# A change to a kernel

A Trainium2 kernel in raw Bass. Each change is traced through the code before it is run; then its result is given, and at the end why.

## The inputs

From the reference program:

~~~python
kernel_name = 'mk_cond_resid_d4_seqx_r8_3bb197'
~~~

The reference program's inputs, by name, type and shape:

~~~text
x: float32 [32, 32, 512]
itok_B_3_7: int32 [32]
itok_B_0_15: int32 [32]
itok_B_0_2: int32 [32]
itok_Bx16_0_63: int32 [32, 16]
itok_B_207_1644: int32 [32]
L0_cond_A: float32 [8, 512, 16]
L0_cond_B: float32 [8, 16, 512]
L1_cond_weight: float32 [16, 512, 512]
L2_cond_W: float32 [512, 512]
L2_cond_lora_A: float32 [5, 512, 32]
L2_cond_lora_B_w: float32 [512, 32]
L3_cond_Wq: float32 [4096, 512]
L3_cond_Wk: float32 [1024, 512]
L3_cond_Wv: float32 [1024, 512]
L3_cond_Wo: float32 [512, 4096]
L3_cond_q_norm_w: float32 [128]
L3_cond_k_norm_w: float32 [128]
L3_cond_k_cache: float32 [64, 32, 8, 128]
L3_cond_v_cache: float32 [64, 32, 8, 128]
~~~

## The kernel

This version passes the check below. Parts that the changes do not touch are left out, as marked.

~~~python
from contextlib import ExitStack
import concourse.bass as bass
from concourse import mybir
F32 = mybir.dt.float32
F32R = mybir.dt.float32r
BF16 = mybir.dt.bfloat16
F16 = mybir.dt.float16
I32 = mybir.dt.int32
I16 = mybir.dt.int16
ALU = mybir.AluOpType
ACT = mybir.ActivationFunctionType
ds = bass.ds
P = 128
B, S, DM = 32, 32, 512
T = B * S
KC = DM // P
TC = T // 512
TT = T // P
BPT = P // S
BPC = 512 // S
HD = 128
HQ, HK = 32, 8
REP = HQ // HK
HALVES = 2
KVH = HK // HALVES
QH = HQ // HALVES
PAGES, PSIZE, NPP = 64, 32, 16
L = NPP * PSIZE
KEYS = L + S
KPAD = 640
KCH = KPAD // P
VCH = L // P
SLOTS = KVH + QH
BLK = 6
OBLK = 4
NBLK = BLK + OBLK
# ... lines 37 to 44 stand in the diff
EPS = 1e-6
SCALE = HD ** -0.5
NEG = -1e30
# ... lines 48 to 55 left out
C_N = C_FREQ + HD // 2
def build(nc, a, out):
    with ExitStack() as ctx:
# ... lines 59 to 62 left out
        x_t = sb("x_t", [P, KC, T])
        x_hi = sb("x_hi", [P, KC, T], F32R)
        x_lo = sb("x_lo", [P, KC, T], F32R)
        rope_c = sb("rope_c", [P, 2, TT, HD])
        rope_s = sb("rope_s", [P, 2, TT, HD])
# ... lines 68 to 70 left out
        len_b = sb("len_b", [P, B + 1])
        v_rows = sb("v_rows", [P, HALVES, B, VCH], I16)
        k_rows = sb("k_rows", [P, HALVES, B, PPP], I16)
        v_idx = sb("v_idx", [P, 2, VCH], I32)
        k_idx = sb("k_idx", [P, 2, PPP], I32)
        ids_row = sb("ids_row", [1, B], I32)
        pages_row = sb("pages_row", [1, B, NPP], I32)
        stat = sb("stat", [P, 2, 6, 4])
        SQ, VAR, INV, Y0, NT, RSTD = range(6)
# ... lines 80 to 82 left out
        at = [-(-nc.sbuf_base // 32) * 32]
        def place(name, shape, dt=F32, p=P):
            t = nc.alloc_sbuf_tensor_at(name, [p] + shape, dt, offset=at[0])
            size = mybir.dt.size(dt)
            for n in shape:
                size *= n
            at[0] += -(-size // 32) * 32
            return t
        store_at = at[0]
        qk = place("qk", [B, SLOTS, S])
        region = at[0]
        at[0] = store_at
        ids0 = place("ids0", [B], I32)
        ids2 = place("ids2", [B], I32)
        mask0 = place("mask0", [B])
        mask2 = place("mask2", [B])
        mask24 = place("mask24", [B])
        lens = place("lens", [B], I32)
        len_tok = place("len_tok", [TT], I32)
        pos = place("pos", [TT])
        bt_v = place("bt_v", [B, VCH], I32)
        bt_k = place("bt_k", [B, PPP], I32)
        norm_w = place("norm_w", [2, HD])
        iota_f = place("iota_f", [L])
        ang = place("ang", [TT, HD // 2])
        cyc = place("cyc", [TT, HD // 2])
        turns = place("turns", [TT, HD // 2])
        sin_t = place("sin_t", [TT, HD // 2])
        sin_h = place("sin_h", [TT, HD // 2])
        cos_t = place("cos_t", [TT, HD // 2])
        at[0] = region
        w_exp = place("w_exp", [4, KC, DM])
# ... lines 115 to 117 left out
        w2a = place("w2a", [KC, N2 * R2])
        w2b = place("w2b", [DM])
        low = place("low", [T])
# ... lines 121 to 128 stand in the diff
        r_out = place("r_out", [2, 512])
        b_sq = place("b_sq", [512])
        at[0] = work
# ... lines 132 to 145 stand in the diff
        w0_in, w2_in = sem("w0_in"), sem("w2_in")
        exp_in = [sem(f"exp_in{s}") for s in range(4)]
        w_in_done = sem("w_in_done")
        q_in = [sem(f"q_in{p}") for p in range(2)]
# ... lines 150 to 161 left out
        l1_done, l1_added = sem("l1_done"), sem("l1_added")
        l2_low_done, l2_low_masked, l2_done, l2_added = (
            sem("l2_low_done"), sem("l2_low_masked"), sem("l2_done"), sem("l2_added"))
        x_hi_ready, x_lo_ready = sem("x_hi_ready"), sem("x_lo_ready")
        w_hi_done, w_lo_done = sem("w_hi_done"), sem("w_lo_done")
        proj_done, sq_done, var_done, inv_done, y0_done = (
            sem("proj_done"), sem("sq_done"), sem("var_done"), sem("inv_done"), sem("y0_done"))
        newton, rstd_done, roped, summed, rn_done = (
            sem("newton"), sem("rstd_done"), sem("roped"), sem("summed"), sem("rn_done"))
        qk_turned, qk_stored, v_copied = sem("qk_turned"), sem("qk_stored"), sem("v_copied")
        v_padded, idx_copied, mask_done = sem("v_padded"), sem("idx_copied"), sem("mask_done")
        s_done, max_done, exp_done, p_turned = (
            sem("s_done"), sem("max_done"), sem("exp_done"), sem("p_turned"))
        pt_a, pt_b, pv_done, inv_l, o_norm, o_turned, o_stored = (
            sem("pt_a"), sem("pt_b"), sem("pv_done"), sem("inv_l"), sem("o_norm"),
# ... lines 177 to 186 stand in the diff
            for p in range(2):
                eng.wait_ge(v_stored[p], 64 * g + 64)
        def settle(eng):
            eng.sem_inc(settled, 1)
        @block.sync
        def _(sp):
            sp.dma_start(ids_row[:], a["ids1"].unsqueeze(0)).then_inc(ids_in, 16)
            sp.dma_start(x_t[:, :, chunk(0)], a["x_t"][:, :, chunk(0)]).then_inc(x_in[0], 16)
            sp.dma_start(w0b[:], a["l0_b"]).then_inc(w0_in, 16)
            sp.dma_start(w0a[:], a["l0_a"]).then_inc(w0_in, 16)
            sp.dma_start(x_t[:, :, chunk(1)], a["x_t"][:, :, chunk(1)]).then_inc(x_in[1], 16)
            sp.wait_ge(ids_in, 16)
            def load_expert(b, s):
                e = sp.value_load(ids_row[0:1, ds(b, 1)], min_val=0, max_val=15)
                if not isinstance(b, int):
                    sp.wait_ge(l1_done, b - 3)
                sp.dma_start(w_exp[:, s], a["l1_w"][ds(e, 1)].rearrange("e p k n -> p (e k) n")
                             ).then_inc(exp_in[s], 16)
            for s in range(4):
                load_expert(s, s)
            sp.dma_start(w2[:], a["l2_w"]).then_inc(w2_in, 16)
            sp.dma_start(w2a[:], a["l2_a"]).then_inc(w2_in, 16)
            for r in range(P // R2):
                sp.dma_start(w2b[R2 * r:R2 * (r + 1)], a["l2_b"]).then_inc(w2_in, 16)
            with sp.Fori(1, B // 4) as i:
                for s in range(4):
# ... lines 213 to 255 stand in the diff
                    load_block(NBLK * g + j)
            for c in range(TC):
                for oc in range(KC):
                    sp.wait_ge(d_added, ADD_AHEAD + 8 * (HALVES - 1) + KC * c + oc + 1)
                    sp.dma_start(out[:, oc, chunk(c)], x_t[:, oc, chunk(c)]).then_inc(out_stored, 16)
# ... lines 261 to 270 stand in the diff
            def qk_tile(g, j, t, first, par):
                m = 8 * j + t
                pool.wait_ge(roped, QKT * g + m + 1)
                c4 = r_cos[:, t % 2].rearrange("p (h d) -> p h d", h=4)
                s4 = r_sin[:, t % 2].rearrange("p (h d) -> p h d", h=4)
                half = HD // 2
# ... lines 277 to 297 stand in the diff
                n = B * g + b
                row = k_rows[:, :].rearrange("p g b c -> p (g b) c")
                nc.gpsimd.tensor_copy(k_idx[:, p], row[:, ds(n, 1)]).then_inc(idx_copied, 1)
                pool.wait_ge(idx_copied, 2 * n + 1)
# ... lines 302 to 308 stand in the diff
                row = v_rows[:, :].rearrange("p g b c -> p (g b) c")
                nc.gpsimd.tensor_copy(v_idx[:, p], row[:, ds(n, 1)]).then_inc(idx_copied, 1)
                pool.wait_ge(idx_copied, 2 * n + 2)
# ... lines 312 to 341 stand in the diff
            act.dma_start(ids0[:], a["ids0"].partition_broadcast(P)).then_inc(const_in, 16)
            act.dma_start(ids2[:], a["ids2"].partition_broadcast(P)).then_inc(const_in, 16)
            act.dma_start(lens[:], a["lens"].partition_broadcast(P)).then_inc(setup_in, 16)
            for q in range(4):
                rows = slice(32 * q, 32 * (q + 1))
                act.dma_start(len_tok[rows], a["lens_q"][q].partition_broadcast(S)).then_inc(setup_in, 16)
# ... lines 348 to 355 left out
            nc.scalar.activation(sin_h[:], ang[:], ACT.Sin, scale=0.5).then_inc(sin_ready, 1)
            for c in range(TC):
                for kc in range(KC):
# ... lines 359 to 365 stand in the diff
            def store_qk(g, m, j, t):
                act.wait_ge(qk_turned, QKT * g + m + 1)
                nc.scalar.copy(
                    qk[:, BPT * t:BPT * (t + 1), ds(4 * j, 4), :],
                    ps[:, 4 + t % 2].rearrange("p (h b s) -> p b h s", h=4, b=BPT)
                ).then_inc(qk_stored, 1)
            def qk_tile(g, j, t, first, par):
                m = 8 * j + t
                act.wait_ge(proj_done, 48 * g + m + 1)
                if not (first and t == 0):
                    act.wait_ge(sq_done, QKT * g + m)
                for h in range(4):
                    ins = nc.scalar.activation(b_sq[:, tile(h)], ps[:, t % 4, tile(h)], ACT.Square,
                                               accum_out=stat[:, t % 2, SQ, h:h + 1])
                ins.then_inc(sq_done, 1)
                act.wait_ge(inv_done, QKT * g + m + 1)
                if not (first and t < 2):
                    act.wait_ge(rstd_done, QKT * g + m - 1)
                nc.scalar.activation(stat[:, t % 2, Y0], stat[:, t % 2, INV], ACT.Sqrt).then_inc(y0_done, 1)
                if t >= 2:
# ... lines 386 to 393 stand in the diff
                    act.wait_ge(p_turned, UNITS * g + s - 1)
                nc.scalar.activation(pr[:, c % 2, 0:KEYS], sm[:, c % 2], ACT.Exp,
                                     bias=sm_min[:, c % 2:c % 2 + 1], scale=-1.0,
                                     accum_out=row_sum[:, c % 2:c % 2 + 1]).then_inc(exp_done, 1)
            def copy_pt(g, s, c):
# ... lines 399 to 401 left out
                nc.scalar.copy(pt[:, c % 2, PTA * P:KPAD], ps[:, 5, 0:KPAD - PTA * P]).then_inc(pt_b, 1)
            def store_o(g, b, s):
                act.wait_ge(o_turned, UNITS * g + s + 1)
                nc.scalar.copy(qk[:, ds(b, 1), KVH:SLOTS, :].rearrange("p b h t -> p (b h t)"),
                               ps[:, 7, :]).then_inc(o_stored, 1)
            def unit_step(g, i, e, c):
# ... lines 408 to 420 stand in the diff
                with act.Fori(0, 2) as i:
                    for e in range(2):
                        for t in range(TT):
                            qk_tile(g, 2 * i + (1 + e), t, False, 1 - e)
                for t in range(TT):
                    if t < 2:
                        store_qk(g, QKT - 2 + t, 4, 6 + t)
                        act.wait_ge(summed, QKT * g + QKT - 1 + t)
                    else:
# ... lines 430 to 436 stand in the diff
                    for e in range(8):
                        unit_step(g, i, e, 8 + e)
                for e in range(3):
                    unit_step(g, UNITS // 8, e, UNITS + e)
                act.wait_ge(o_stored, B * g + B)
# ... lines 442 to 448 stand in the diff
                                k = 4 * e + 2 * c + pair
                                act.wait_ge(d_done, 16 * g + 8 * i + k + D_AHEAD - 1)
                                nc.scalar.copy(
                                    o_hi[:, pair].rearrange("p h (b t) -> p b h t", t=S),
                                    qk[:, 16 * c:16 * (c + 1), ds(8 * i + (KVH + 4 * e + 2 * pair), 2), :]
                                ).then_inc(o_hi_ready, 1)
        @block.vector
        def _(dve):
# ... lines 457 to 462 stand in the diff
                ins.then_inc(setup, 1)
                dve.wait_ge(setup, steps[0])
# ... lines 465 to 468 left out
            nc.vector.tensor_scalar(mask2[:], ids2[:], col(C_P32), 0.5, ALU.is_equal, ALU.mult)
            nc.vector.tensor_scalar(mask24[:], ids2[:], 4.0, 0.5, ALU.is_equal,
                                    ALU.mult).then_inc(masks_ready, 1)
            dve.wait_ge(masks_ready, 1)
            def per_seq(ap, n=16):
                return ap.unsqueeze(2).to_broadcast([ap.shape[0], n, S])
            def seqs(ap):
                return ap.rearrange("p (b t) -> p b t", t=S)
            for c in range(TC):
                dve.wait_ge(l0_low_done, c + 1)
                nc.vector.tensor_tensor(seqs(low[:, chunk(c)]), seqs(ps[:, c]),
                                        per_seq(mask0[:, 16 * c:16 * c + 16]),
                                        ALU.mult).then_inc(l0_low_masked, 1)
            def add_to_x(bank, oc, c, done):
                nc.vector.tensor_tensor(x_t[:, oc, chunk(c)], x_t[:, oc, chunk(c)], ps[:, bank],
                                        ALU.add).then_inc(done, 1)
            for c in range(TC):
                for oc in range(KC):
                    dve.wait_ge(l0_done, KC * c + oc + 1)
                    add_to_x((2 + KC * c + oc) % 8, oc, c, l0_added)
            dve.wait_ge(setup_in, 16 * 14)
            nc.vector.tensor_scalar(pos[:], len_tok[:], col(C_M32), None, ALU.add).then_inc(setup, 1)
            steps[0] += 1
            nc.vector.tensor_copy(len_b[:, 0:B], lens[:])
            nc.vector.memset(len_b[:, B:B + 1], 0.0)
            nc.vector.tensor_copy(iota16[:], iota_f[:])
            nc.vector.tensor_scalar(v_rows[:, 0], bt_v[:], float(PSIZE), col(C_M32), ALU.mult, ALU.add)
            nc.vector.tensor_scalar(k_rows[:, 0], bt_k[:], float(P), col(C_P), ALU.mult, ALU.add)
            dve.wait_ge(setup, 1)
            link(nc.vector.tensor_tensor(
                ang[:], pos[:].unsqueeze(2).to_broadcast([P, TT, HD // 2]),
                consts[:, C_FREQ:C_N].unsqueeze(1).to_broadcast([P, TT, HD // 2]), ALU.mult))
            nc.vector.tensor_scalar(v_rows[:, 1], v_rows[:, 0], float(PAGES * PSIZE), None, ALU.add)
            nc.vector.tensor_scalar(k_rows[:, 1], k_rows[:, 0], float(PAGES * P), None, ALU.add)
            link(nc.vector.tensor_scalar(cyc[:], ang[:], 1.0 / TWO_PI, ROUND, ALU.mult, ALU.add))
            link(nc.vector.tensor_scalar(turns[:], cyc[:], ROUND, None, ALU.subtract))
# ... lines 505 to 515 stand in the diff
                                        per_seq(mask2[:, 16 * c:16 * c + 16]), ALU.mult)
                dve.wait_ge(l2_low_done, 2 * c + 2)
                nc.vector.tensor_tensor(seqs(low4[:, chunk(c)]), seqs(ps[0:R2, 5]),
                                        per_seq(mask24[0:R2, 16 * c:16 * c + 16]),
                                        ALU.mult).then_inc(l2_low_masked, 1)
                dve.wait_ge(l2_done, c + 1)
                for oc in range(KC):
                    add_to_x(oc, oc, c, l2_added)
                for kc in range(KC):
                    dve.wait_ge(x_hi_ready, KC * c + kc + 1)
                    nc.vector.tensor_tensor(x_lo[:, kc, chunk(c)], x_t[:, kc, chunk(c)],
                                            x_hi[:, kc, chunk(c)].bitcast(F32),
                                            ALU.subtract).then_inc(x_lo_ready, 1)
            def rope_tables():
                dve.wait_ge(sin_ready, 1)
                link(nc.vector.tensor_tensor(cos_t[:], sin_h[:], sin_h[:], ALU.mult))
                link(nc.vector.tensor_scalar(cos_t[:], cos_t[:], -2.0, 1.0, ALU.mult, ALU.add))
                half = HD // 2
                for n in range(2):
                    for h in range(2):
                        cols = slice(half * h, half * (h + 1))
                        w = norm_w[:, n, cols].unsqueeze(1).to_broadcast([P, TT, half])
                        nc.vector.tensor_tensor(rope_c[:, n, :, cols], cos_t[:], w, ALU.mult)
# ... lines 539 to 547 stand in the diff
            def heads(ap):
                return ap.rearrange("p (h d) -> p h d", h=4)
            def scale_tile(g, m, t, first):
                dve.wait_ge(summed, QKT * g + m + 1)
                dve.wait_ge(rstd_done, QKT * g + m + 1)
                if not (first and t < 2):
                    dve.wait_ge(qk_turned, QKT * g + m - 1)
                p = t % 2
# ... lines 556 to 561 stand in the diff
                dve.wait_ge(sq_done, QKT * g + m + 1)
                nc.vector.tensor_scalar(stat[:, p, VAR], stat[:, p, SQ], 1.0 / HD, EPS,
                                        ALU.mult, ALU.add).then_inc(var_done, 1)
                dve.wait_ge(var_done, QKT * g + m + 1)
                nc.vector.reciprocal(stat[:, p, INV], stat[:, p, VAR]).then_inc(inv_done, 1)
                if not (first and t < 2):
                    dve.wait_ge(rn_done, QKT * g + m - 1)
                for dst, tab in ((r_cos, rope_c), (r_sin, rope_s)):
# ... lines 570 to 575 stand in the diff
                if not first:
                    dve.wait_ge(max_done, UNITS * g + 4 * b - 4)
                nc.vector.tensor_scalar(mask[:, p, 0:L], iota16[:], len_b[:, ds(b, 1)], NEG,
                                        ALU.is_ge, ALU.mult).then_inc(mask_done, 1)
            def unit_step(g, i, e, c):
# ... lines 581 to 587 left out
                if c < UNITS:
                    b = 2 * i + e // 4
                    if e % 4 == 0:
                        dve.wait_ge(mask_done, (B + 1) * g + b + 1)
# ... lines 592 to 598 stand in the diff
                        batch_mask(g, b + 1, 1 - e // 4, c < 4)
                if 2 <= c < UNITS + 2:
# ... lines 601 to 604 left out
                    nc.vector.tensor_scalar(o_sb[:, p], ps[:, 6, 0:P], row_inv[:, p:p + 1], None,
                                            ALU.mult).then_inc(o_norm, 1)
                if 1 <= c <= UNITS:
# ... lines 608 to 610 left out
                    nc.vector.tensor_copy(pt[:, 1 - p, 0:PTA * P], ps[:, 4, 0:PTA * P]).then_inc(pt_a, 1)
            with dve.Fori(0, HALVES) as g:
                for t in range(TT):
                    qk_tile(g, 0, t, True, 0)
                with dve.Fori(0, 2) as i:
                    for e in range(2):
# ... lines 617 to 623 stand in the diff
                batch_mask(g, 0, 0, True)
                for c in range(8):
                    unit_step(g, 0, c, c)
                with dve.Fori(1, UNITS // 8) as i:
# ... lines 628 to 631 left out
                with dve.Fori(0, 2) as i:
                    for e in range(2):
                        for c in range(TC):
                            for pair in range(2):
                                dve.wait_ge(o_hi_ready, 16 * g + 8 * i + 4 * e + 2 * c + pair + 1)
                                nc.vector.tensor_tensor(
                                    o_lo[:, pair].rearrange("p h (b t) -> p b h t", t=S),
                                    qk[:, 16 * c:16 * (c + 1), ds(8 * i + (KVH + 4 * e + 2 * pair), 2), :],
                                    o_hi[:, pair].bitcast(F32).rearrange("p h (b t) -> p b h t", t=S),
                                    ALU.subtract).then_inc(o_lo_ready, 1)
                dve.wait_ge(d_done, 16 * g + 16 + D_AHEAD)
                for c in range(TC):
                    for oc in range(KC):
                        add_to_x(KC * c + oc, oc, c, d_added)
        @block.tensor
        def _(pe):
            def mm(o, lhsT, rhs, start, stop):
                return nc.tensor.matmul(o, lhsT, rhs, start=start, stop=stop)
            pe.wait_ge(w0_in, 32)
            for c in range(TC):
                pe.wait_ge(x_in[c], 16)
                for kc in range(KC):
                    ins = mm(ps[:, c], w0b[:, kc], x_t[:, kc, chunk(c)], kc == 0, kc == KC - 1)
                ins.then_inc(l0_low_done, 1)
            for c in range(TC):
                pe.wait_ge(l0_low_masked, TC if c else 1)
# ... lines 658 to 681 stand in the diff
                else:
                    pe.wait_ge(l2_added, KC)
                for n, (cols, o) in enumerate(((slice(0, P), ps[:, 4]), (slice(P, N2 * R2), ps[0:R2, 5]))):
                    for kc in range(KC):
                        ins = mm(o, w2a[:, kc, cols], x_t[:, kc, chunk(c)], kc == 0, kc == KC - 1)
                    ins.then_inc(l2_low_done, 1)
                for oc in range(KC):
                    for kc in range(KC):
                        mm(ps[:, oc], w2[:, kc, tile(oc)], x_t[:, kc, chunk(c)], kc == 0, False)
                pe.wait_ge(l2_low_masked, c + 1)
                for oc in range(KC):
                    mm(ps[:, oc], w2b[:, tile(oc)], low[:, chunk(c)], False, False)
                    ins = mm(ps[:, oc], w2b[0:R2, tile(oc)], low4[:, chunk(c)], False, True)
                ins.then_inc(l2_done, 1)
            pe.wait_ge(x_lo_ready, TC * KC)
            def project(t, par):
                for kc in range(KC):
                    for n, (x, w) in enumerate(((x_hi, w_hi), (x_hi, w_lo), (x_lo, w_hi))):
                        ins = mm(ps[:, t % 4], x[:, kc, tile(t)], w[par][:, chunk(kc)],
                                 kc == 0 and n == 0, kc == KC - 1 and n == 2)
                ins.then_inc(proj_done, 1)
            def turn_qk(g, m, t, first):
                pe.wait_ge(rn_done, QKT * g + m + 1)
                if not (first and t < 2):
                    pe.wait_ge(qk_stored, QKT * g + m - 1)
                for h in range(4):
# ... lines 708 to 714 stand in the diff
                        pe.wait_ge(roped, QKT * g + m - 3)
                    project(t, par)
                    if t >= 2:
                        turn_qk(g, m - 2, t - 2, first)
                    elif not first:
                        turn_qk(g, m - 2, t + 6, False)
# ... lines 721 to 734 stand in the diff
                pe.wait_ge(pt_b, UNITS * g + s + 1)
                if k == 0:
                    pe.wait_ge(v_in[b2], 16 * VCH * nth_v[0] + 16 * VCH)
                    pe.wait_ge(vn_in[b2], 16 * nth_v[0] + 16)
# ... lines 739 to 745 stand in the diff
                pe.wait_ge(o_norm, UNITS * g + s + 1)
                if e % 4 == 0 and c >= 4:
                    pe.wait_ge(o_stored, B * g + b)
                nc.tensor.transpose(ps[:, 7, tile(e % 4)], o_sb[:, c % 2], ident).then_inc(o_turned, 1)
            def turn_p(g, s, c):
# ... lines 751 to 754 left out
                for ch in range(KCH):
                    o = ps[:, 4, tile(ch)] if ch < PTA else ps[:, 5, tile(ch - PTA)]
                    ins = nc.tensor.transpose(o, pr[:, c % 2, tile(ch)], ident)
                ins.then_inc(p_turned, 1)
            nth, nth_v = [0], [0]
            def unit_step(g, i, e, c):
                s = 8 * i + e
                nth[0] = 16 * g + i
# ... lines 763 to 771 left out
            with pe.Fori(0, HALVES) as g:
                pe.wait_ge(d_added, 8 * g + ADD_AHEAD)
                block_of(g, 0, 0, True)
# ... lines 775 to 781 stand in the diff
                    else:
                        pe.wait_ge(v_copied, 8 * g + t - 3)
                    project(t, 1)
                    if t < 2:
                        turn_qk(g, QKT - 2 + t, 6 + t, False)
                for c in range(8):
                    unit_step(g, 0, c, c)
                with pe.Fori(1, UNITS // 8) as i:
                    for e in range(8):
                        unit_step(g, i, e, 8 + e)
                for e in range(3):
# ... lines 793 to 799 stand in the diff
                            for h in range(2):
                                for oc in range(KC):
                                    cols = slice(512 * (2 * pair + h) + P * oc, 512 * (2 * pair + h) + P * (oc + 1))
                                    for n, (w, o) in enumerate(((w_hi, o_hi), (w_hi, o_lo), (w_lo, o_hi))):
                                        ins = mm(ps[:, KC * c + oc], w[par][:, cols], o[:, pair, h],
                                                 q == 0 and pair == 0 and h == 0 and n == 0,
                                                 q == OBLK - 1 and pair == 1 and h == 1 and n == 2)
                            ins.then_inc(d_done, 1)
def kernel(x, itok_B_3_7, itok_B_0_15, itok_B_0_2, itok_Bx16_0_63, itok_B_207_1644,
# ... lines 809 to 817 left out
    def blocks(w, g, n):
        w = np.asarray(w)[g * n * 512:(g + 1) * n * 512]
        return [fold(w[512 * j:512 * (j + 1)]).reshape(P, BW) for j in range(n)]
    wo = np.asarray(L3_cond_Wo).reshape(DM, HALVES, OBLK, 4, HD).transpose(1, 2, 4, 3, 0)
    l3_w = []
    for g in range(HALVES):
        l3_w += blocks(L3_cond_Wk, g, 1) + blocks(L3_cond_Wq, g, OBLK) + blocks(L3_cond_Wv, g, 1)
        l3_w += [wo[g, j].reshape(P, BW) for j in range(OBLK)]
    kc = np.asarray(L3_cond_k_cache).reshape(PAGES, PSIZE, HALVES, KVH, HD).transpose(2, 0, 4, 3, 1)
    kc = np.ascontiguousarray(kc)
    vc = np.asarray(L3_cond_v_cache).reshape(PAGES, PSIZE, HALVES, KVH * HD).transpose(2, 0, 1, 3)
# ... lines 829 to 831 left out
    const[:, C_P16], const[:, C_P32], const[:, C_M32], const[:, C_P] = rows // R0, rows // R2, rows % S, rows
    const[:, C_FREQ:] = 1.0 / 10000.0 ** (np.arange(0, HD, 2) / HD)
# ... lines 834 to 858 left out
    a["v_new"] = nc.dram_tensor("v_new_dram", [HALVES * B, S, KVH * HD], F32, kind="Internal").ap()
# ... lines 860 to 864 left out
~~~

## The check

Each version is built for the chip and then run in the instruction-level simulator with its race detector on. The run must end, and the outputs must be finite and agree with the reference within bounds. A version can fail by a data race, a semaphore race, a deadlock, NaN or inf, wrong values, a read of memory that it has not written, or a refusal by the build. The simulator fills memory that was never written with NaN and refuses most reads of bytes that still belong to an earlier tile. The race detector takes semaphore waits and drains, with what follows from them, as order. Queue order serves between TensorE's matmuls and transposes, except in the row-tile case below; on another engine it does not order a compute instruction's write after an earlier compute instruction's read, whatever the distance. It also counts as data races, when nothing orders them, two engines on one PSUM bank and 32-partition quadrant, reads included; two matmuls from different row tiles of one tiling mode into one bank and quadrant; and two Pool instructions in which different Q7 cores both read or both write the same 16 partitions, the cores being counted from each operand's start partition. A wait on an engine's compute instruction covers its earlier compute instructions. Most reads of SBUF or PSUM bytes last written under another tensor's name are refused, padding included.

## Change 1, to the kernel above

~~~diff
--- before.py
+++ after.py
@@ -37,8 +37,10 @@
 BW = KC * 512
 QKT = 5 * TT
 UNITS = B * KVH
-SPP = 12
+SPP = 13
 PPP = NPP - SPP
+PIECES = 8
+PW = BW // PIECES
 PTA = 3
 R0, N0 = 16, 8
 R2, N2 = 32, 5
@@ -121,8 +123,9 @@
         low4 = place("low4", [T], p=R2)
         at[0] = region
         w_in = place("w_in", [BW])
-        w_hi = place("w_hi", [BW], F32R), place("w_hi1", [BW], F32R)
-        w_lo = place("w_lo", [BW], F32R), place("w_lo1", [BW], F32R)
+        w_hi0, w_lo0 = place("w_hi0", [BW], F32R), place("w_lo0", [BW], F32R)
+        w_hi1, w_lo1 = place("w_hi1", [BW], F32R), place("w_lo1", [BW], F32R)
+        w_hi, w_lo = (w_hi0, w_hi1), (w_lo0, w_lo1)
         work = at[0]
         r_cos = place("r_cos", [2, 512])
         r_sin = place("r_sin", [2, 512])
@@ -132,14 +135,21 @@
         o_hi = place("o_hi", [2, 2, 512], F32R)
         o_lo = place("o_lo", [2, 2, 512], F32R)
         at[0] = region
-        k_buf = place("k_buf", [2, NPP, KVH, S])
-        v_buf = place("v_buf", [2, KCH, KVH * HD])
-        qk_st = place("qk_st", [2, SLOTS, S])
-        sm = place("sm", [2, KEYS])
-        pr = place("pr", [2, KPAD])
-        pt = place("pt", [2, KPAD])
-        o_sb = place("o_sb", [2, P])
-        mask = place("mask", [2, KEYS], BF16)
+        k_buf, v_buf, qk_st = [None] * 2, [None] * 2, [None] * 2
+        for p in range(2):
+            k_buf[p] = place(f"k_buf{p}", [NPP + 1, KVH, S])
+            v_buf[p] = place(f"v_buf{p}", [KCH, KVH * HD])
+            qk_st[p] = place(f"qk_st{p}", [QH, S])
+            if p == 0:
+                assert at[0] <= region + 3 * 4 * BW
+                sm = place("sm", [2, KEYS])
+                pr = place("pr", [2, KPAD])
+                pt = place("pt", [2, KPAD])
+                o_sb = place("o_sb", [2, P])
+                mask = place("mask", [2, KEYS], BF16)
+                assert at[0] <= work
+        KA = NPP // 2 + 1
+        SC = 512 - KA * S
         ps = ctx.enter_context(nc.psum_tensor("ps", [P, 8, 512], F32))
         ids_in, const_in, setup_in = sem("ids_in"), sem("const_in"), sem("setup_in")
         x_in = [sem(f"x_in{c}") for c in range(TC)]
@@ -177,10 +187,15 @@
             sem("o_turned"), sem("o_stored"))
         o_hi_ready, o_lo_ready, d_done, d_added = (
             sem("o_hi_ready"), sem("o_lo_ready"), sem("d_done"), sem("d_added"))
-        D_AHEAD, ADD_AHEAD, LO_AHEAD = 8, 8, 4
+        L1_AHEAD = 8
+        D_AHEAD, ADD_AHEAD, LO_AHEAD = 8, 8, PIECES
         block = ctx.enter_context(nc.Block())
         def chunk(c):
             return slice(512 * c, 512 * (c + 1))
+        def piece(q):
+            return slice(PW * q, PW * (q + 1))
+        def pieces_at(t):
+            return [t - 2] if 2 <= t < 6 else [2 * t - 8, 2 * t - 7] if t >= 6 else []
         def tile(t):
             return slice(P * t, P * (t + 1))
         def b_done(eng, g):
@@ -213,43 +228,60 @@
                     load_expert(4 * i + s, s)
             sp.wait_ge(l1_done, B)
             def load_block(n):
-                sp.wait_ge(w_lo_done, 4 * n + LO_AHEAD)
+                sp.wait_ge(w_lo_done, PIECES * n + LO_AHEAD)
                 sp.dma_start(w_in[:], a["l3_w"][ds(n, 1)].rearrange("n p w -> p (n w)")
                              ).then_inc(w_in_done, 16)
-            def load_batch(g, b, p, first):
-                settle(sp)
+            def load_keys(g, b, p, free=None):
                 pages = nc.values_load_multi_w_load_instructions(
                     pages_row[0:1, ds(b, 1), 0:SPP], engines=[mybir.EngineType.SP], min_val=0,
                     max_val=PAGES - 1, skip_runtime_bounds_check_because="ids of cache pages")[1]
-                if not first:
-                    sp.wait_ge(s_done, UNITS * g + 4 * b - 4)
-                sp.dma_start(qk_st[:, p], qk[:, ds(b, 1)].rearrange("p b h t -> p (b h) t")
+                if free is not None:
+                    sp.wait_ge(s_done, free)
+                sp.dma_start(qk_st[p][:], qk[:, ds(b, 1), KVH:SLOTS].rearrange("p b h t -> p (b h) t")
+                             ).then_inc(q_in[p], 16)
+                sp.dma_start(k_buf[p][:, NPP], qk[:, ds(b, 1), 0:KVH].rearrange("p b h t -> p (b h) t")
                              ).then_inc(q_in[p], 16)
                 for j in range(SPP):
                     sp.dma_start(
-                        k_buf[:, p, j],
+                        k_buf[p][:, j],
                         a["k_t"][ds(PAGES * g + pages[j], 1)].rearrange("n p h t -> p (n h) t")
                     ).then_inc(k_in[p], 16)
+            def load_values(g, b, p, first):
                 if first:
-                    sp.wait_ge(v_padded, 2 * g + 2)
+                    sp.wait_ge(v_padded, 2 * g + (p + 1))
+                    settle(sp)
+                    b_done(sp, g)
                 else:
                     sp.wait_ge(pv_done, UNITS * g + 4 * b - 4)
-                sp.dma_start(v_buf[0:S, p, VCH], a["v_new"][ds(B * g + b, 1)].rearrange("n t w -> (n t) w")
+                settle(sp)
+                sp.dma_start(v_buf[p][0:S, VCH], a["v_new"][ds(B * g + b, 1)].rearrange("n t w -> (n t) w")
                              ).then_inc(vn_in[p], 16)
             with sp.Fori(0, HALVES) as g:
                 with sp.Fori(0, BLK) as j:
                     load_block(NBLK * g + j)
-                for t in range(TT):
+                def store_v(t):
                     sp.wait_ge(v_copied, 8 * g + (t + 1))
+                    settle(sp)
                     sp.dma_start(
                         a["v_new"][ds(B * g + BPT * t, BPT)].rearrange("n t w -> (n t) w"),
                         r_sin[:, t % 2]).then_inc(v_stored[t % 2], 16)
-                b_done(sp, g)
-                for b in range(2):
-                    load_batch(g, b, b, True)
+                sp.wait_ge(proj_done, 48 * g + QKT)
+                sp.wait_ge(w_lo_done, PIECES * (NBLK * g + BLK) + LO_AHEAD)
+                sp.wait_ge(qk_stored, QKT * g + QKT)
+                for t in range(2):
+                    store_v(t)
+                load_keys(g, 0, 0)
+                for t in range(2, TT):
+                    store_v(t)
+                load_values(g, 0, 0, True)
+                load_keys(g, 1, 1)
+                load_values(g, 1, 1, True)
                 with sp.Fori(1, B // 2) as i:
                     for p in range(2):
-                        load_batch(g, 2 * i + p, p, False)
+                        b = 2 * i + p
+                        settle(sp)
+                        load_keys(g, b, p, free=UNITS * g + 4 * b - 4)
+                        load_values(g, b, p, False)
                 sp.wait_ge(o_stored, B * g + B)
                 settle(sp)
                 with sp.Fori(BLK, NBLK) as j:
@@ -261,10 +293,10 @@
             sp.wait_ge(out_stored, 16 * TC * KC)
         @block.gpsimd
         def _(pool):
-            def split_low(g, j, part):
+            def split_low(j, part):
                 n, par = j
-                cols = chunk(part)
-                pool.wait_ge(w_hi_done, 4 * n + (part + 1))
+                cols = piece(part)
+                pool.wait_ge(w_hi_done, PIECES * n + (part + 1))
                 nc.gpsimd.tensor_tensor(w_lo[par][:, cols], w_in[:, cols],
                                         w_hi[par][:, cols].bitcast(F32),
                                         ALU.subtract).then_inc(w_lo_done, 1)
@@ -277,21 +309,8 @@
                 nc.gpsimd.tensor_tensor(c4[:, :, 0:half], c4[:, :, 0:half], s4[:, :, half:HD], ALU.add)
                 nc.gpsimd.tensor_tensor(c4[:, :, half:HD], c4[:, :, half:HD], s4[:, :, 0:half],
                                         ALU.add).then_inc(summed, 1)
-                pool.wait_ge(y0_done, QKT * g + m + 1)
-                y, v = stat[:, t % 2, Y0], stat[:, t % 2, VAR]
-                w, r = stat[:, t % 2, NT], stat[:, t % 2, RSTD]
-                nc.gpsimd.tensor_tensor(w, y, y, ALU.mult).then_inc(newton, 1)
-                pool.wait_ge(newton, 3 * (QKT * g + m) + 1)
-                nc.gpsimd.tensor_tensor(w, w, v, ALU.mult).then_inc(newton, 1)
-                pool.wait_ge(newton, 3 * (QKT * g + m) + 2)
-                settle(pool)
-                nc.gpsimd.tensor_scalar(w, w, -0.5, 1.5, ALU.mult, ALU.add).then_inc(newton, 1)
-                pool.wait_ge(newton, 3 * (QKT * g + m) + 3)
-                if not (first and t < 2):
-                    pool.wait_ge(rn_done, QKT * g + m - 1)
-                nc.gpsimd.tensor_tensor(r, y, w, ALU.mult).then_inc(rstd_done, 1)
-                if 3 <= t < 7:
-                    split_low(g, (NBLK * g + j + 1, 1 - par), t - 3)
+                for part in pieces_at(t):
+                    split_low((NBLK * g + j + 1, 1 - par), part)
             def fetch(g, b, p, first):
                 if not first:
                     pool.wait_ge(s_done, UNITS * g + 4 * b - 4)
@@ -302,7 +321,7 @@
                 settle(pool)
                 for j in range(PPP):
                     pool.indirect_dma_start(
-                        k_buf[:, p, SPP + j].rearrange("p h t -> p (h t)"), None, a["k_rows"],
+                        k_buf[p][:, SPP + j].rearrange("p h t -> p (h t)"), None, a["k_rows"],
                         bass.IndirectOffsetOnAxis(k_idx[:, p, j:j + 1], 0)).then_inc(k_in2[p], 16)
                 if not first:
                     pool.wait_ge(pv_done, UNITS * g + 4 * b - 4)
@@ -312,30 +331,32 @@
                 settle(pool)
                 for c in range(VCH):
                     pool.indirect_dma_start(
-                        v_buf[:, p, c], None, a["v_rows"],
+                        v_buf[p][:, c], None, a["v_rows"],
                         bass.IndirectOffsetOnAxis(v_idx[:, p, c:c + 1], 0)).then_inc(v_in[p], 16)
             with pool.Fori(0, HALVES) as g:
-                for part in range(4):
-                    split_low(g, (NBLK * g, 0), part)
+                for part in range(PIECES):
+                    split_low((NBLK * g, 0), part)
                 for t in range(TT):
                     qk_tile(g, 0, t, True, 0)
                 with pool.Fori(0, 2) as i:
                     for e in range(2):
                         for t in range(TT):
                             qk_tile(g, 2 * i + (1 + e), t, False, 1 - e)
-                b_done(pool, g)
-                settle(pool)
                 for p in range(2):
-                    nc.gpsimd.memset(v_buf[:, p, VCH], 0.0).then_inc(v_padded, 1)
-                for b in range(2):
-                    fetch(g, b, b, True)
+                    if p == 0:
+                        pool.wait_ge(proj_done, 48 * g + QKT)
+                    else:
+                        b_done(pool, g)
+                    settle(pool)
+                    nc.gpsimd.memset(v_buf[p][:, VCH], 0.0).then_inc(v_padded, 1)
+                    fetch(g, p, p, True)
                 with pool.Fori(1, B // 2) as i:
                     for p in range(2):
                         fetch(g, 2 * i + p, p, False)
                 with pool.Fori(0, 2) as i:
                     for e in range(2):
-                        for part in range(4):
-                            split_low(g, (NBLK * g + BLK + 2 * i + e, e), part)
+                        for part in range(PIECES):
+                            split_low((NBLK * g + BLK + 2 * i + e, e), part)
         @block.scalar
         def _(act):
             act.dma_start(consts[:], a["consts"]).then_inc(const_in, 16)
@@ -359,7 +380,7 @@
                     act.wait_ge(l2_added, KC * c + kc + 1)
                     nc.scalar.copy(x_hi[:, kc, chunk(c)], x_t[:, kc, chunk(c)]).then_inc(x_hi_ready, 1)
             def split_high(n, par, part):
-                cols = chunk(part)
+                cols = piece(part)
                 if part == 0:
                     act.wait_ge(w_in_done, 16 * n + 16)
                 nc.scalar.copy(w_hi[par][:, cols], w_in[:, cols]).then_inc(w_hi_done, 1)
@@ -386,8 +407,8 @@
                     store_qk(g, m - 2, j, t - 2)
                 elif not first:
                     store_qk(g, m - 2, j - 1, t + 6)
-                if 3 <= t < 7:
-                    split_high(NBLK * g + j + 1, 1 - par, t - 3)
+                for part in pieces_at(t):
+                    split_high(NBLK * g + j + 1, 1 - par, part)
             def exp_unit(g, s, c):
                 act.wait_ge(max_done, UNITS * g + s + 1)
                 if c >= 2:
@@ -408,13 +429,13 @@
                 s = 8 * i + e
                 if c < UNITS:
                     exp_unit(g, s, c)
-                if c >= 4 and c % 4 == 2 and c >= 6:
+                if c >= 6 and c % 4 == 2:
                     store_o(g, 2 * i + (e // 4 - 1), s - 3)
                 if 1 <= c <= UNITS:
                     copy_pt(g, s - 1, c - 1)
             with act.Fori(0, HALVES) as g:
                 act.wait_ge(d_done, 16 * g + 4)
-                for part in range(4):
+                for part in range(PIECES):
                     split_high(NBLK * g, 0, part)
                 for t in range(TT):
                     qk_tile(g, 0, t, True, 0)
@@ -430,7 +451,6 @@
                         act.wait_ge(v_stored[t % 2], 64 * g + 16 * (t // 2))
                     act.wait_ge(proj_done, 48 * g + QKT + t + 1)
                     nc.scalar.copy(r_sin[:, t % 2], ps[:, t % 4]).then_inc(v_copied, 1)
-                b_done(act, g)
                 for c in range(8):
                     unit_step(g, 0, c, c)
                 with act.Fori(1, UNITS // 8) as i:
@@ -442,7 +462,7 @@
                 with act.Fori(0, 2) as i:
                     for e in range(2):
                         act.wait_ge(d_done, 16 * g + 8 * i + 4 * e + D_AHEAD - 4)
-                        for part in range(4):
+                        for part in range(PIECES):
                             split_high(NBLK * g + BLK + 2 * i + e, e, part)
                         for c in range(TC):
                             for pair in range(2):
@@ -457,6 +477,7 @@
             dve.sem_inc(d_done, D_AHEAD)
             dve.sem_inc(d_added, ADD_AHEAD)
             dve.sem_inc(w_lo_done, LO_AHEAD)
+            dve.sem_inc(l1_added, L1_AHEAD)
             steps = [0]
             def link(ins):
                 steps[0] += 1
@@ -505,11 +526,10 @@
             for part in (PI_A, PI_B, PI_C):
                 link(nc.vector.scalar_tensor_tensor(ang[:], turns[:], -part, ang[:], ALU.mult, ALU.add))
             nc.vector.tensor_scalar(ang[:], ang[:], PI_IN, -PI_IN, ALU.min, ALU.max).then_inc(rad_ready, 1)
-            def add_l1(b, s):
-                dve.wait_ge(l1_done, b + 1)
+            def add_l1(b, s, par):
                 cols = x_t[:, :, ds(S * b, S)]
-                nc.vector.tensor_tensor(cols, cols, ps[:, 4 + s, 0:KC * S].rearrange("p (k t) -> p k t", k=KC),
-                                        ALU.add).then_inc(l1_added, 1)
+                own = ps[:, 4 - 4 * par + s].rearrange("p (k t) -> p k t", k=KC)[:, :, S * s:S * (s + 1)]
+                nc.vector.tensor_tensor(cols, cols, own, ALU.add).then_inc(l1_added, 1)
             def layer2(c):
                 dve.wait_ge(l2_low_done, 2 * c + 1)
                 nc.vector.tensor_tensor(seqs(low[:, chunk(c)]), seqs(ps[:, 4]),
@@ -539,9 +559,11 @@
                         nc.vector.scalar_tensor_tensor(rope_s[:, n, :, cols], sin_t[:], 1.0 - 2.0 * h, w,
                                                        ALU.mult, ALU.mult)
             for c in range(TC):
-                with dve.Fori(0, 4) as i:
-                    for s in range(4):
-                        add_l1(4 * i + (16 * c + s), s)
+                with dve.Fori(0, 2) as i:
+                    for par in range(2):
+                        dve.wait_ge(l1_done, 8 * i + (16 * c + 4 * par + 4))
+                        for s in range(4):
+                            add_l1(8 * i + (16 * c + 4 * par + s), s, par)
                 if c == 0:
                     rope_tables()
                 layer2(c)
@@ -556,6 +578,17 @@
                 nc.vector.tensor_tensor(
                     heads(r_out[:, p]), heads(r_cos[:, p]),
                     stat[:, p, RSTD].unsqueeze(2).to_broadcast([P, 4, HD]), ALU.mult).then_inc(rn_done, 1)
+            def newton_step(g, m, t):
+                dve.wait_ge(y0_done, QKT * g + m + 1)
+                y, v = stat[:, t % 2, Y0], stat[:, t % 2, VAR]
+                w, r = stat[:, t % 2, NT], stat[:, t % 2, RSTD]
+                nc.vector.tensor_tensor(w, y, y, ALU.mult).then_inc(newton, 1)
+                dve.wait_ge(newton, 3 * (QKT * g + m) + 1)
+                nc.vector.tensor_tensor(w, w, v, ALU.mult).then_inc(newton, 1)
+                dve.wait_ge(newton, 3 * (QKT * g + m) + 2)
+                nc.vector.tensor_scalar(w, w, -0.5, 1.5, ALU.mult, ALU.add).then_inc(newton, 1)
+                dve.wait_ge(newton, 3 * (QKT * g + m) + 3)
+                nc.vector.tensor_tensor(r, y, w, ALU.mult).then_inc(rstd_done, 1)
             def qk_tile(g, j, t, first, n):
                 m = 8 * j + t
                 p = t % 2
@@ -570,6 +603,7 @@
                     ins = nc.vector.tensor_tensor(heads(dst[:, p]), heads(ps[:, t % 4]),
                                                   tab[:, n, t].unsqueeze(1).to_broadcast([P, 4, HD]), ALU.mult)
                 ins.then_inc(roped, 1)
+                newton_step(g, m, t)
                 if not (first and t == 0):
                     scale_tile(g, m - 1, (t - 1) % 8, first and t - 1 < 2)
             def batch_mask(g, b, p, first):
@@ -592,7 +626,7 @@
                     dve.wait_ge(s_done, UNITS * g + s + 1)
                     settle(dve)
                     nc.vector.tensor_tensor_reduce(
-                        out=sm[:, p], in0=ps[:, 2 * p:2 * p + 2].rearrange("p b n -> p (b n)")[:, 0:KEYS],
+                        out=sm[:, p], in0=ps[:, 2 * p:2 * p + 2].rearrange("p b n -> p (b n)")[:, SC:SC + KEYS],
                         in1=mask[:, e // 4], scale=-SCALE, scalar=BIG, op0=ALU.add, op1=ALU.min,
                         accum_out=sm_min[:, p:p + 1]).then_inc(max_done, 1)
                     if e % 4 == 2:
@@ -617,7 +651,7 @@
                         for t in range(TT):
                             qk_tile(g, 2 * i + (1 + e), t, False, 1)
                 scale_tile(g, QKT - 1, 7, False)
-                b_done(dve, g)
+                dve.wait_ge(proj_done, 48 * g + 48)
                 settle(dve)
                 nc.vector.memset(pr[:, :, KEYS:KPAD], 0.0)
                 nc.vector.memset(mask[:, :, L:KEYS], 0.0)
@@ -658,24 +692,25 @@
                 for oc in range(KC):
                     mm(ps[:, (2 + KC * c + oc) % 8], w0a[:, tile(oc)], low[:, chunk(c)], True,
                        True).then_inc(l0_done, 1)
-            def expert(b, s):
-                pe.wait_ge(exp_in[s], 4 * b + (16 - 4 * s))
+            def expert(t, s, par):
+                b = 4 * t + s
+                pe.wait_ge(exp_in[s], 16 * t + 16)
+                pe.wait_ge(l1_added, b + 1)
                 for oc in range(KC):
                     for kc in range(KC):
-                        ins = mm(ps[:, 4 + s, S * oc:S * (oc + 1)], w_exp[:, s, kc, tile(oc)],
-                                 x_t[:, kc, ds(S * b, S)], kc == 0, kc == KC - 1)
+                        ins = mm(ps[:, 4 - 4 * par + s, tile(oc)], w_exp[:, s, kc, tile(oc)],
+                                 x_t[:, kc, ds(P * t, P)], kc == 0, kc == KC - 1)
                 ins.then_inc(l1_done, 1)
             pe.wait_ge(l0_added, TC * KC)
             for c in range(TC):
-                for s in range(4):
-                    if c:
-                        pe.wait_ge(l2_low_masked, c)
-                    expert(16 * c + s, s)
-                with pe.Fori(1, 4) as i:
-                    for s in range(4):
-                        pe.wait_ge(l1_added, 4 * i + (16 * c + s - 3))
-                        expert(4 * i + (16 * c + s), s)
-                pe.wait_ge(l1_added, 16 * (c + 1))
+                if c:
+                    pe.wait_ge(l2_low_masked, c)
+                    pe.wait_ge(l2_added, KC * c)
+                with pe.Fori(0, 2) as i:
+                    for par in range(2):
+                        for s in range(4):
+                            expert(2 * i + (4 * c + par), s, par)
+                pe.wait_ge(l1_added, 16 * (c + 1) + L1_AHEAD)
                 if c == 0:
                     pe.wait_ge(w2_in, 16 * 6)
                     pe.wait_ge(l0_added, TC * KC)
@@ -708,7 +743,7 @@
                     ins = nc.tensor.transpose(ps[:, 4 + t % 2, tile(h)], r_out[:, t % 2, tile(h)], ident)
                 ins.then_inc(qk_turned, 1)
             def block_of(g, j, par, first):
-                pe.wait_ge(w_lo_done, 4 * (NBLK * g + j) + 4 + LO_AHEAD)
+                pe.wait_ge(w_lo_done, PIECES * (NBLK * g + j + 1) + LO_AHEAD)
                 for t in range(TT):
                     m = 8 * j + t
                     if not (first and t < 4):
@@ -721,14 +756,15 @@
             def scores(g, s, c, e):
                 p, b2, k = c % 2, e // 4, e % 4
                 if k == 0:
-                    pe.wait_ge(q_in[b2], 16 * nth[0] + 16)
+                    pe.wait_ge(q_in[b2], 32 * nth[0] + 32)
                     pe.wait_ge(k_in[b2], 16 * SPP * nth[0] + 16 * SPP)
                     pe.wait_ge(k_in2[b2], 16 * PPP * nth[0] + 16 * PPP)
                 if c >= 2:
                     pe.wait_ge(max_done, UNITS * g + s - 1)
-                q = qk_st[:, b2, KVH + REP * k:KVH + REP * (k + 1), :].rearrange("p h t -> p (h t)")
-                mm(ps[:, 2 * p], q, k_buf[:, b2, :, k, :], True, True)
-                mm(ps[:, 2 * p + 1, 0:S], q, qk_st[:, b2, k], True, True).then_inc(s_done, 1)
+                q = qk_st[b2][:, REP * k:REP * (k + 1), :].rearrange("p h t -> p (h t)")
+                mm(ps[:, 2 * p, SC:512], q, k_buf[b2][:, 0:KA, k], True, True)
+                mm(ps[:, 2 * p + 1, 0:KEYS - KA * S], q, k_buf[b2][:, KA:NPP + 1, k], True,
+                   True).then_inc(s_done, 1)
             def values(g, s, c, e):
                 p, b2, k = c % 2, e // 4, e % 4
                 pe.wait_ge(pt_a, UNITS * g + s + 1)
@@ -739,7 +775,7 @@
                 if c >= 1:
                     pe.wait_ge(o_norm, UNITS * g + s)
                 for ch in range(KCH):
-                    ins = mm(ps[:, 6, 0:P], pt[:, p, tile(ch)], v_buf[:, b2, ch, HD * k:HD * (k + 1)],
+                    ins = mm(ps[:, 6, 0:P], pt[:, p, tile(ch)], v_buf[b2][:, ch, HD * k:HD * (k + 1)],
                              ch == 0, ch == KCH - 1)
                 ins.then_inc(pv_done, 1)
             def turn_o(g, s, c, e, b):
@@ -775,7 +811,7 @@
                 with pe.Fori(0, 2) as i:
                     for e in range(2):
                         block_of(g, 2 * i + (1 + e), 1 - e, False)
-                pe.wait_ge(w_lo_done, 4 * (NBLK * g + 5) + 4 + LO_AHEAD)
+                pe.wait_ge(w_lo_done, PIECES * (NBLK * g + BLK) + LO_AHEAD)
                 for t in range(TT):
                     if t < 4:
                         pe.wait_ge(roped, QKT * g + QKT + t - 3)
@@ -793,7 +829,7 @@
                     unit_step(g, UNITS // 8, e, UNITS + e)
                 for q in range(OBLK):
                     par = q % 2
-                    pe.wait_ge(w_lo_done, 4 * (NBLK * g + BLK + q) + 4 + LO_AHEAD)
+                    pe.wait_ge(w_lo_done, PIECES * (NBLK * g + BLK + q + 1) + LO_AHEAD)
                     for c in range(TC):
                         for pair in range(2):
                             pe.wait_ge(o_lo_ready, 16 * g + 4 * q + 2 * c + pair + 1)
~~~

### Trace

1. Hunks in order.
- Constants: SPP 12→13, so PPP = 3; PIECES = 8, PW = 256.
- Placement: order becomes w_in, w_hi0, w_lo0, w_hi1, w_lo1; k_buf, v_buf and qk_st are split per parity, and k_buf gets a 17th page.
- L1_AHEAD = 8, LO_AHEAD = 8, `piece`, `pieces_at`.
- SP: key and value loads are separated; `load_keys(g, 0, 0)` moves in front of most of the V stores.
- Pool: eight pieces, the Newton steps leave, and parity 0 is padded and fetched before `b_done`.
- ACT: pieces; `b_done(act, g)` goes.
- DVE: `sem_inc(l1_added, 8)`, grouped `add_l1`, `newton_step`, the score slice SC, and `b_done` becomes a proj_done wait.
- PE: experts over 128 columns and eight banks; scores in 288 + 256 columns; new w_lo_done counts.

2. Space of the overlay. KVH = 4 and QH = 16. From region: k_buf0 17·4·32·4 = 8704, v_buf0 10240 to 18944, qk_st0 2048 to 20992. The first assert allows 24576. sm ends at 25344, pr at 30464, pt at 35584, o_sb at 36608, mask at 38784; work is at 40960. k_buf1 runs 38784–47488, v_buf1 to 57728, qk_st1 to 59776. Both asserts hold.

3. Do eight pieces cover a block? `pieces_at` gives 0..3 for t = 2..5, then 4,5 and 6,7. Load n waits for w_lo_done 8n+8, of which 8 are preset, so all 8n earlier pieces are done. PE waits 8(n+1)+8. In block j, ACT writes w_hi[1-par] after proj_done 48g+8j+t+1, so block j-1 has been read. Closed.

4. Can an expert's wider read meet the add? `expert` reads `x_t[:, kc, ds(P * t, P)]`, columns of four sequences. `add_l1` starts only after `l1_done` reaches 8i+16c+4par+4: 4 for the first group, 8 for the second, 32 for the last. All four readers of the tile are finished by then. Bank reuse: b = 8 waits l1_added ≥ 9, so one real add, of b = 0 in bank 4, is complete. At c = 1, `l2_low_masked` and `l2_added` free banks 4, 5 and 0–3. The slice S·s:S·(s+1) of each 128-column group is the sequence's own. Closed.

5. Newton on DVE. For m it waits y0_done m+1; ACT's Sqrt needs inv_done m+1, incremented by DVE just before, and rstd_done m-1, already reached. So there is no cycle. Overwriting RSTD needs the read of m-2 finished: `dve.wait_ge(rn_done, QKT * g + m - 1)` precedes it. Overwriting NT or VAR is covered by the newton and rstd_done waits. The Trainium skill says that DVE's drain does not make a same-engine read-after-write safe, and here each step has its own wait. Closed.

6. Are the scores laid out contiguously? KA = 9, SC = 224. The first matmul fills columns 224–511 of bank 2p, the second 0–255 of bank 2p+1. DVE reads flat 224 to 768, which is 544 keys. Pages 0–12 come from SP, 13–15 from Pool, and page 16 from qk; q_in waits 32·nth+32 for its two DMAs. Closed.

7. Does parity 0 land early on live SBUF? k_buf0 covers w_in and the start of w_hi0; v_buf0 covers w_hi0 and w_lo0; qk_st0 lies in w_lo0. Block 4 is the last one on par 0, done at proj_done 48g+40. SP also waits w_lo_done for six blocks, so w_in is fully read, and qk_stored 40g+40, so qk is complete. Pool's own last split precedes its copy into k_idx, and the idx_copied wait covers it. pr, pt, sm and mask lie over w_lo0, w_hi1 and w_lo1, freed by proj_done 48g+48. SBUF closes.

8. k_buf1 and v_buf1 lie over the last bytes of w_lo1 and over r_cos, r_sin, r_out and b_sq. SP reaches `load_keys(g, 1, 1)` only after `b_done(sp, g)` inside `load_values(g, 0, 0, True)`, and Pool waits `b_done` for p = 1. v_stored at 64g+64 implies all eight V copies. Closed.

9. PSUM between the V projection and the first scores. `project(t, 1)` writes bank t % 4, and ACT reads it with `nc.scalar.copy(r_sin[:, t % 2], ps[:, t % 4])`, raising v_copied. PE's V loop waits `v_copied, 8 * g + t - 3`: at t = 7 that is 8g+4, so tiles 0–3 have been read, while tiles 4, 5, 6, 7 sit in banks 0, 1, 2, 3. PE then goes to `unit_step(g, 0, 0, 0)`. What holds `scores` until tiles 4 and 5 are copied?

10. For s = 0, c = 0 it waits on q_in[0] ≥ 32, k_in[0] ≥ 208 and k_in2[0] ≥ 48 (g = 0). The max_done wait applies from c = 2. q_in and k_in come from `load_keys(g, 0, 0)`, issued after `store_v(0)` and `store_v(1)`: SP has seen v_copied 2, not 5 or 6. k_in2 comes from Pool's fetch, which waits only `proj_done, 48 * g + QKT` for p = 0. The old loader called `b_done(sp, g)` before any key load, and Pool did the same, so both counts used to imply eight copies. Now none does.

11. Could another path close it? ACT's copy of tile 4 waits v_stored[0] ≥ 32, the store of tile 2, which SP issues after the key loads. Nothing from that copy flows into q_in[0], k_in[0] or k_in2[0]. PE lines of `unit_step` are left out, so a wait there cannot be read; no printed line supplies one. Program order on PE orders the projection before the scores but says nothing of ACT's read.

12. So `mm(ps[:, 2 * p, SC:512], ...)` writes bank 0 and its partner bank 1 while ACT may still read V tiles 4 and 5. At c = 1 banks 2 and 3 meet tiles 6 and 7 the same way. The Trainium skill states that a TensorE write and a ScalarE read of one bank and quadrant at once is a collision, whichever columns are touched, and guards PSUM by bank and quadrant. If the scores come first, V values are spoilt as well.

13. Weighing: the layout, Newton move, expert grouping and piece counts all close. The unordered pair in step 12 exists on every schedule that the printed waits allow, at the first half's first score. The forecast is a data race on PSUM banks 0–3 between PE's first scores and ACT's last V copies. The remaining doubt is the unseen part of `unit_step`.

Verdict before the run: it fails with a data race (chance of passing: 10 in 100).

### Result

The version failed with a data race.

~~~text
PsumBankConflict: PSUM bank conflict (core 0): Activation READ(ps) and the earlier PE WRITE(ps) both use PSUM bank 0, partitions 0-31, and nothing orders them: the earlier instruction is PE instruction #1329 and engine Activation is only synchronized with PE instructions through #1292.
Prior Instruction I-5861 :  PE Matmult wait:S[k_in20]>=R[PE_tmp_5858] out=[dt.float32@ps_set+224:[[4096, 128], [1, 288]]] in=[dt.float32@k_buf0_87_set:[[2176, 128], [128, 9], [1, 32]], dt.float32@qk_st0_89_set:[[512, 128], [1, 128]]] start_tensor_calc=True stop_tensor_calc=True tile_size=(128, 128) tile_position=(0, 0) 
Current Instruction I-2482 : ACT TensorCopy wait:S[proj_done]>=R[Activation_tmp_2479] out=[dt.float32@r_sin_82_set:[[1024, 128], [1, 512]]] in=[dt.float32@ps_set:[[4096, 128], [1, 512]]]  update:S[v_copied]++1
~~~

## Trying a fix

Steps 9 to 12 found this fault. PE's `Matmult` writes `ps_set+224` in bank 0 after waiting on `k_in20`, while ACT's `TensorCopy` into `r_sin` still reads that bank. Removing `b_done` ahead of the parity 0 loads set it off. PE needs all eight `v_copied` counts before its first unit.

~~~diff
--- before.py
+++ after.py
@@ -821,4 +821,5 @@
                     if t < 2:
                         turn_qk(g, QKT - 2 + t, 6 + t, False)
+                pe.wait_ge(v_copied, 8 * g + 8)
                 for c in range(8):
                     unit_step(g, 0, c, c)
~~~

The count 8g+8 covers ACT's reads of V tiles 4 to 7 in banks 0 to 3, so the scores of units 0 and 1 both come after them. No cycle arises: the copies need projections already issued and SP stores, and neither needs a score. The early loads of parity 0 stay. The remaining risk is a second fault in the attention units or the overlay, hidden until now; the printed waits seem to close those. Chance of passing: 83 in 100.

The patched version passed the check.

The run confirms that the added wait orders the last V copies before the scores; it was not run on a chip. It cures the fault, with more order than needed. The cause's "PE needs all eight `v_copied` counts before its first unit" is too strong: banks 0 and 1 need 8g+6, and 8g+8 is due only for banks 2 and 3, which the scores at c = 1 write (a left-out line of PE's `unit_step` may already order those). The scores of unit 0 can no longer overlap copies 6 and 7. `scores` could hold the two waits.

## Why change 1 failed

The deciding rule is on the Trainium skill's PSUM page: a TensorE write and a ScalarE read of one bank and quadrant must not overlap. Before the change, `b_done` stood ahead of every key load and fetch, and through their semaphores implied all eight V copies. A chip could be harmed, by a collision or by scores overwriting V before it is copied (not run).

The trace in hindsight. Steps 9 to 12 decided it and hold: the loop's last `v_copied` wait stops at tile 3, and no printed wait of the first scores reaches the copies of tiles 4 and 5.

Step 11 rested on left-out lines of `unit_step`. The message settles that doubt for the first scores, since nothing there orders the pair. It does not settle it for the scores at c = 1, which step 12 adds for banks 2 and 3; that part still rests on the left-out lines. The patched version adds only one wait on `v_copied` and passes, which supports the closings of steps 2 to 8 in the simulator.

To carry over. When a change moves loads ahead of a joint wait such as `b_done`, list every consumer that relied on that wait through the load's semaphore. Check the PSUM banks it reuses as well as the SBUF bytes.
